# A change to a kernel

A Trainium2 kernel in raw Bass for eight cores. Each change is traced through the code before it is run; then its result is given, and at the end why.

## The inputs

From the reference program:

~~~python
kernel_name = 'mk_hybrid_d2_jaxref_1024_d737d4'
~~~

The reference program's inputs, by name, type and shape, before any split over the cores:

~~~text
L0_attn_a_x: float32 [8, 2048, 1024]
L0_attn_a_W_qkv: float32 [3072, 1024]
L0_attn_a_W_out: float32 [1024, 1024]
L0_attn_a_b_out: float32 [1024]
L0_attn_b_W_q: float32 [1024, 1024]
L0_attn_b_W_k: float32 [1024, 1024]
L0_attn_b_W_v: float32 [1024, 1024]
L0_attn_b_W_o: float32 [1024, 1024]
L0_attn_b_k_lod1: float32 [64, 2048]
L0_attn_b_v_lod1: float32 [64, 2048]
L0_attn_b_k_lod2: float32 [64, 2048]
L0_attn_b_v_lod2: float32 [64, 2048]
L0_ffn_w12: float32 [8, 2048, 1024]
L0_ffn_w3: float32 [8, 1024, 1024]
L0_ffn_shared_w1: float32 [4096, 1024]
L0_ffn_shared_w2: float32 [4096, 1024]
L0_ffn_shared_w3: float32 [1024, 4096]
L0_ffn_router_w: float32 [8, 1024]
L0_ffn_expert_bias: float32 [8]
L1_attn_a_W_DQ: float32 [1024, 32]
L1_attn_a_b_DQ: float32 [32]
L1_attn_a_W_UQ: float32 [32, 1024]
L1_attn_a_b_UQ: float32 [1024]
L1_attn_a_W_DKV: float32 [1024, 32]
L1_attn_a_b_DKV: float32 [32]
L1_attn_a_W_UK: float32 [32, 1024]
L1_attn_a_b_UK: float32 [1024]
L1_attn_a_W_UV: float32 [32, 1024]
L1_attn_a_b_UV: float32 [1024]
L1_attn_a_W_QR: float32 [32, 256]
L1_attn_a_b_QR: float32 [256]
L1_attn_a_W_KR: float32 [1024, 32]
L1_attn_a_b_KR: float32 [32]
L1_attn_a_W_O: float32 [1024, 1024]
L1_attn_a_b_O: float32 [1024]
L1_attn_b_Wq_w: float32 [1024, 1024]
L1_attn_b_Wq_b: float32 [1024]
L1_attn_b_Wk_w: float32 [1024, 1024]
L1_attn_b_Wk_b: float32 [1024]
L1_attn_b_Wv_w: float32 [1024, 1024]
L1_attn_b_Wv_b: float32 [1024]
L1_attn_b_Wo_w: float32 [1024, 1024]
L1_attn_b_Wo_b: float32 [1024]
L1_ffn_ln_gamma: float32 [1024]
L1_ffn_ln_beta: float32 [1024]
L1_ffn_mu: float32 [1024, 16, 16]
L1_ffn_scale: float32 [1]
L1_ffn_w1: float32 [16, 1024, 256]
L1_ffn_b1: float32 [16, 256]
L1_ffn_w2: float32 [16, 256, 1024]
L1_ffn_b2: float32 [16, 1024]
~~~

## The kernel

This version passes the check below. Parts that the changes do not touch are left out, as marked.

~~~python
import numpy as np
import ml_dtypes
from contextlib import ExitStack, contextmanager
import concourse.bass as bass
import concourse.mybir as mybir
from concourse.bass_utils import run_bass_kernel_spmd
F32 = mybir.dt.float32
BF16 = mybir.dt.bfloat16
AF = mybir.ActivationFunctionType
ALU = mybir.AluOpType
AX = mybir.AxisListType
BF = ml_dtypes.bfloat16
D = 1024
N = 2048
NT = N // 128
DC = D // 128
# ... lines 17 to 145 left out
class P:
# ... lines 147 to 155 left out
    def sem(self, name):
# ... lines 157 to 160 left out
    def put(self, eng, fn, inc, wait):
        w = []
        for it in wait:
            if it is None:
                continue
            self.sem(it[0])
            if self.passed[eng].get(it[0], 0) >= it[1]:
                continue
            self.passed[eng][it[0]] = it[1]
            w = [x for x in w if x[0] != it[0]] + [it]
        tok = None
        if inc:
            self.sem(inc)
            self.cnt[inc] += 16 if inc.startswith("D") else 1
            tok = (inc, self.cnt[inc])
        self.q[eng].append((fn, inc, w))
        return tok
    def mm(self, fn, wait=(), inc=True):
        return self.put("tensor", fn, "pe" if inc else None, wait)
    def ve(self, fn, wait=()):
        return self.put("vector", fn, "dve", wait)
    def sc(self, fn, wait=()):
        return self.put("scalar", fn, "act", wait)
    def po(self, fn, wait=()):
        return self.put("gpsimd", fn, "gp", wait)
    def _emit(self, eng, fn, inc, wait):
# ... lines 187 to 192 left out
        return self.put(eng, fn, inc, w + list(wait or []))
    def t(self, fn, wait=None):
        return self._emit("tensor", fn, "pe", wait)
    def v(self, fn, wait=None):
        return self._emit("vector", fn, "dve", wait)
    def s(self, fn, wait=None):
        return self._emit("scalar", fn, "act", wait)
    def g(self, fn, wait=None):
        return self._emit("gpsimd", fn, "gp", wait)
    def dma(self, fn, wait=None, q="sync", sem=None):
        return self._emit(q, fn, sem or ("Dsy" if q == "sync" else "Dgp"), wait)
# ... lines 204 to 207 left out
    def mmgroup(self, entries):
        last = None
        nn = len(entries)
        for i, (fn, w) in enumerate(entries):
            last = self.t(lambda e, fn=fn, i=i: fn(e, i == 0, i == nn - 1), wait=w)
        return last
    def group(self, fns, wait=()):
        nn = len(fns)
        tok = None
        for i, fn in enumerate(fns):
            tok = self.mm(lambda e, fn=fn, i=i: fn(e, i == 0, i == nn - 1),
                          wait if i == 0 else (), inc=(i == nn - 1))
        return tok
    def bar(self, engines=("tensor", "vector", "scalar", "gpsimd")):
        waits = [(s, cc) for s, cc in self.cnt.items() if cc > 0]
        for en in engines:
            self.put(en, None, None, waits)
# ... lines 225 to 228 left out
    def flush(self, blk):
        for en in ENGINES:
# ... lines 231 to 233 left out
            def runner(e, items=items):
                for fn, inc, waits in items:
                    ahead = waits if fn is None else waits[:-1]
# ... lines 237 to 258 left out
def _sbt(nc, name, shape, dt):
    _UNIQ[0] += 1
    return nc.sbuf_tensor(f"{name}_{_UNIQ[0]}", shape, dt)
# ... lines 262 to 264 left out
def make_ctx(nc, es, p, W, io_names):
    c = Ctx()
    c.nc, c.es, c.p, c.W = nc, es, p, W
    c.hbm = {}
    for name, arr in W.items():
        dt = BF16 if arr.dtype == BF else F32
        c.hbm[name] = nc.dram_tensor(name, list(arr.shape), dt, kind="ExternalInput").ap()
    for name, shape, kind in io_names:
        c.hbm[name] = nc.dram_tensor(name, shape, F32, kind=kind).ap()
    sb = lambda nm, sh, dt=F32: es.enter_context(_sbt(nc, "S_" + nm, sh, dt))
    c.sb = sb
    c.xT = [sb(f"xT{i}", [128, N]) for i in range(DC)]
    c.yT = [sb(f"yT{i}", [128, N], BF16) for i in range(DC)]
    c.ident = sb("ident", [128, 128], BF16)
    c.ones_col_bf = sb("ones_col_bf", [128, 1], BF16)
    c.ones_row_bf = sb("ones_row_bf", [1, 128], BF16)
    c.ones_bf = sb("ones_bf", [128, 128], BF16)
# ... lines 282 to 285 left out
    c.epscol = sb("epscol", [128, 1])
    return c
def load_consts(c):
# ... lines 289 to 293 left out
    for nm, dst in (("ident_bf", c.ident), ("ones_col_bf", c.ones_col_bf),
                    ("ones_row_bf", c.ones_row_bf)):
        tok = p.dma(lambda e, nm=nm, dst=dst: e.dma_start(out=dst[:], in_=c.hbm[nm]))
    p.dwait(tok)
    p.barall()
class Bank:
    def __init__(self, ap):
        self.ap = ap
# ... lines 302 to 385 stand in the diff
    for h in range(2):
        tok = c.p.put("gpsimd", lambda e, h=h: e.dma_start(
            out=dst[:, 4 * h:4 * h + 4, :], in_=src[:, 4 * h:4 * h + 4, col0:col0 + cols]),
            sem, wait)
    return tok
def emit_attn(c, cfg):
    p, nc = c.p, c.nc
    causal = cfg["causal"]
    scale = cfg["scale"]
    with scope(c) as ses:
        E = ses.enter_context
# ... lines 397 to 408 left out
        bank = [Bank(ps[:, 512 * i:512 * (i + 1)]) for i in range(8)]
# ... lines 410 to 416 left out
        w_t = {}
        def load_qk(pr, wait=()):
# ... lines 419 to 423 left out
        for j, nm in enumerate(("bq_col", "bk_col", "bout_col")):
# ... lines 425 to 429 left out
        ytok = {}
# ... lines 431 to 433 left out
        proj_banks = [bank[i] for i in (0, 1, 2, 3)]
        def nxt(banks):
            rot[0] += 1
            return banks[rot[0] % len(banks)]
# ... lines 438 to 452 left out
        def qk_block(pr, j, nb, b, wait=()):
            sl = slice(512 * nb, 512 * (nb + 1))
            w = wqk[pr % 2][j]
            for i in range(DC):
                tok = p.mm(lambda e, i=i: e.matmul(
                    b.ap, w[:, i, :], c.yT[i][:, sl], start=(i == 0), stop=(i == DC - 1)),
                    b.free + [ytok[nb][-1], w_t[pr][j]] if i == 0 else (), inc=(i == DC - 1))
                if i < DC - 1:
                    yield
            dst = qa[pr] if j == 0 else kt_[pr % 2]
            s = scale if j == 0 else 1.0
            if cfg.get("bq_col"):
                ev = p.ve(lambda e: e.tensor_scalar(
                    dst[:, sl], b.ap, bcols[:, 8 * j + pr:8 * j + pr + 1], s,
                    ALU.add, ALU.mult), [tok] + b_t + list(wait))
            else:
                ev = p.ve(lambda e: e.tensor_scalar_mul(dst[:, sl], b.ap, s),
                          [tok] + list(wait))
            b.free = [ev]
            qk_t[(pr, j, nb)] = ev
            qk_t[(pr, "mm")] = tok
            yield
# ... lines 475 to 477 left out
        def norm_bound(pr, banks):
            mx = []
            for j in range(2):
                for nb in range(4):
                    sl = slice(512 * nb, 512 * (nb + 1))
                    src = qa[pr] if j == 0 else kt_[pr % 2]
                    sq = p.ve(lambda e, src=src, sl=sl: e.tensor_mul(
# ... lines 485 to 492 left out
            m1 = p.ve(lambda e: e.tensor_reduce(nb_t[:, 0:1], nb_mx[:, 0:4], AX.X, ALU.max), [m])
            m2 = p.ve(lambda e: e.tensor_reduce(nb_t[:, 1:2], nb_mx[:, 4:8], AX.X, ALU.max), [m])
            m3 = p.ve(lambda e: e.tensor_mul(nb_t[:, 2:3], nb_t[:, 0:1], nb_t[:, 1:2]), [m2])
            l1 = p.sc(lambda e: e.activation(nb_t[:, 3:4], nb_t[:, 2:3], AF.Ln), [m3])
            l2 = p.sc(lambda e: e.activation(nb_t[:, 4:5], nb_t[:, 3:4], AF.Exp, scale=0.5),
                      [l1])
            nb_tok[pr] = p.ve(lambda e: e.tensor_scalar(
                nbias[pr % 2][:], nb_t[:, 4:5], -1.0, -2.0, ALU.mult, ALU.add),
                [l2, exp_last.get(pr - 2)])
            yield
        with scope(c) as les:
            L = ln_bufs(c, les.enter_context)
            if cfg.get("bv_row"):
# ... lines 506 to 524 stand in the diff
                    for i in range(DC):
                        sl = slice(512 * nb, 512 * (nb + 1))
                        L.done.append(p.po(lambda e, i=i, sl=sl: e.tensor_add(
                            c.xT[i][:, sl], c.xT[i][:, sl], c.yT[i][:, sl]),
                            [ytok[nb][i]]))
# ... lines 530 to 532 left out
        pt = [E(_sbt(nc, f"apt{i}", [128, 2, 512], BF16)) for i in range(3)]
# ... lines 534 to 541 left out
        for _ in norm_bound(0, fb):
# ... lines 543 to 574 left out
        for pr in range(8):
# ... lines 576 to 662 left out
    c.ytok = dt("mytok", [N, 1024], BF16)
# ... lines 664 to 667 left out
def moe_cast(c, n, wait=()):
    for _ in range(n):
# ... lines 670 to 673 left out
        rows = slice(128 * e8, 128 * e8 + 128)
        c.mw_t = c.p.put("gpsimd", lambda e, u=u, rows=rows: e.dma_start(
            out=c.mw[u][rows, :], in_=c.hbm["moe_u"][u, rows, :]), "Dmc", wait)
def emit_moe(c):
# ... lines 678 to 680 left out
    with scope(c) as ses:
        E = ses.enter_context
# ... lines 683 to 695 left out
        bank = [Bank(ps[:, 512 * i:512 * (i + 1)]) for i in range(8)]
        rot = [0]
        def nxt(banks):
            rot[0] += 1
            return banks[rot[0] % len(banks)]
        s12_t, s3_t = {}, {}
        def load_s12(k, wait=()):
            if k < 32:
                s12_t[k] = p.put("gpsimd", lambda e: e.dma_start(
                    out=sw12[k % 3][:], in_=c.hbm["moe_sw12_p"][k]), f"Dms{k % 3}", wait)
        def load_s3(u, wait=()):
            if u < 8:
                s3_t[u] = p.put("gpsimd", lambda e: e.dma_start(
                    out=sw3[u % 2][:], in_=c.hbm["moe_sw3_p"][u]), f"Dmt{u % 2}", wait)
# ... lines 710 to 715 left out
        for nm, dst in (("m_ltri", tri), ("m_idf", idf), ("m_tokid", tokid)):
            cst = p.put("sync", lambda e, nm=nm, dst=dst: e.dma_start(
                out=dst[:], in_=c.hbm[nm]), "Dmq", ())
        with scope(c) as les:
# ... lines 720 to 725 left out
            sc, sl_, m8, gt, eq, pre, mk, pm, i0, i1, cum, tot = (
# ... lines 727 to 729 left out
            ne, nt8, st = f32("mne", [8]), f32("mnt", [8]), f32("mst", [8])
# ... lines 731 to 735 left out
            for nm, dst in (("m_iota", iot), ("m_thr", thr16), ("m_pcol", pcol)):
                cst = p.put("sync", lambda e, nm=nm, dst=dst: e.dma_start(
                    out=dst[:], in_=c.hbm[nm]), "Dmq", ())
            zt = p.po(lambda e: e.memset(zero[:], 0.0))
            z_t = p.put("sync", lambda e: e.dma_start(
                out=c.slots.rearrange("(p i) two -> p (i two)", p=128), in_=zero[:]),
                "Dmz", [zt])
# ... lines 743 to 758 stand in the diff
                    b = nxt(bank[0:3])
                    tv = b.ap.bitcast(BF16)
                    w = list(b.free)
                    for i in range(DC):
                        mm = p.mm(lambda e, i=i, nt=nt, tv=tv: e.transpose(
# ... lines 764 to 775 left out
            V = lambda fn, w=(): p.ve(fn, w)
# ... lines 777 to 1044 left out
        for _ in range(26):
# ... lines 1046 to 1056 left out
        for _ in sh:
            pass
        p.barall()
def emit_l0b(c):
    p, nc = c.p, c.nc
    SC = 1.0 / 8.0
    with scope(c) as ses:
        E = ses.enter_context
# ... lines 1065 to 1081 left out
        bank = [Bank(ps[:, 512 * i:512 * (i + 1)]) for i in range(8)]
# ... lines 1083 to 1088 left out
        w_t = {}
        wv_t = {}
        def load_qk(pr, wait=()):
            w_t[pr] = [p.put("gpsimd", lambda e, j=j, k=k: e.dma_start(
                out=wqk[pr % 2][j], in_=c.hbm[f"l0b_w{k}_p"][pr]), f"Dw{k}{pr % 2}", wait)
                for j, k in enumerate("qk")]
        def load_v(g, wait=()):
            wv_t[g] = p.put("gpsimd", lambda e: e.dma_start(
                out=wv[g % 2], in_=c.hbm["l0b_wv_p"][g]), f"Dwv{g % 2}", wait)
# ... lines 1098 to 1107 left out
        ytok = {}
        rot = [0]
        def nxt(banks):
            rot[0] += 1
            return banks[rot[0] % len(banks)]
# ... lines 1113 to 1120 left out
        def v_tile(g, nt, b):
# ... lines 1122 to 1128 left out
            ev = p.sc(lambda e: e.activation(vt[g % 2][:, nt, :], b.ap[:, 0:256], AF.Copy),
                      [tok, av_last.get(2 * g - 3)])
            b.free = [ev]
            v_t[g] = ev
            v_mm[g] = tok
# ... lines 1134 to 1147 stand in the diff
            p.put("gpsimd", lambda e: e.dma_start(out=cos2, in_=c.hbm["rope_cos2"]), "Dl0",
                  ln_done + [spill_t])
            rope_t = p.put("gpsimd", lambda e: e.dma_start(out=sin2, in_=c.hbm["rope_sin2"]),
                           "Dl0", ())
            kl_t = p.put("gpsimd", lambda e: e.dma_start(out=kl2, in_=c.hbm["l0b_klod1gT2"]),
                         "Dl1", ())
        pt = [E(_sbt(nc, f"bpt{i}", [128, 2, 512], BF16)) for i in range(3)]
# ... lines 1155 to 1159 left out
        t1 = E(_sbt(nc, "bt1", [128, 512], F32))
# ... lines 1161 to 1167 left out
        def qk_block(pr, j, nb):
            sl = slice(512 * nb, 512 * (nb + 1))
            w = wqk[pr % 2][j]
            b = nxt(fb)
            for i in range(DC):
                tok = p.mm(lambda e, i=i, b=b: e.matmul(
                    b.ap, w[:, i, :], c.yT[i][:, sl], start=(i == 0), stop=(i == DC - 1)),
                    b.free + [ytok[nb][-1], w_t[pr][j]] if i == 0 else (), inc=(i == DC - 1))
                if i < DC - 1:
                    yield 1
            qk_t[(pr, "mm")] = tok
            dst = qa[pr] if j == 0 else kt_[pr % 2]
            s = SC if j == 0 else 1.0
            e1 = p.ve(lambda e, b=b: e.scalar_tensor_tensor(
                hs[:], b.ap, s, sin2[:, sl], ALU.mult, ALU.mult),
                [tok, rope_t, hs_free[0]] + ln_done)
            e2 = p.ve(lambda e, b=b: e.scalar_tensor_tensor(
                t1[:], b.ap, s, cos2[:, sl], ALU.mult, ALU.mult), [t1_free[0]])
            b.free = [e2]
            yield
            b = nxt(fb)
            pm = p.mm(lambda e, b=b: e.matmul(b.ap, pisb[:], hs[:], start=True, stop=True),
                      b.free + [e1, c_t])
            hs_free[0] = pm
            e3 = p.ve(lambda e, b=b: e.tensor_tensor(dst[:, sl], t1[:], b.ap, ALU.add),
                      [pm, e2] + ([s_last.get(pr - 2)] if j == 1 else []))
            b.free = [e3]
            t1_free[0] = e3
            qk_t[(pr, j, nb)] = e3
            yield
# ... lines 1198 to 1357 left out
        for _ in next_pair(0):
# ... lines 1359 to 1376 left out
        for pr in range(8):
# ... lines 1378 to 1485 left out
def emit_l1a(c):
    p, nc = c.p, c.nc
    SC = float(1.0 / np.sqrt(160.0))
    with scope(c) as ses:
        E = ses.enter_context
# ... lines 1491 to 1506 left out
        pt = [E(_sbt(nc, f"lpt{i}", [128, 2, 512], BF16)) for i in range(4)]
# ... lines 1508 to 1517 left out
        bank = [Bank(ps[:, 512 * i:512 * (i + 1)]) for i in range(8)]
        def cast_in(dst, name, sem):
            return p.put("gpsimd", lambda e: e.dma_start(out=dst, in_=c.hbm[name]), sem, ())
# ... lines 1521 to 1533 left out
        def nxt(banks):
            rot[0] += 1
            return banks[rot[0] % len(banks)]
        fb = [bank[6], bank[7]]
        sq_free = [None]
        def norm_max(src, rows, out, banks, wait):
            sq = p.ve(lambda e: e.tensor_mul(sqk[0:rows, :], src, src), wait + [sq_free[0]])
# ... lines 1541 to 1551 left out
        with scope(c) as les:
            L = ln_bufs(c, les.enter_context)
            ytok = {}
            def latents(nb):
                sl = slice(512 * nb, 512 * (nb + 1))
                b = bank[nb % 2]
                tok = p.group([lambda e, st, sp, i=i: e.matmul(
                    b.ap[0:96, :], wc[:, i, :], c.yT[i][:, sl], start=st, stop=sp)
                    for i in range(DC)], b.free + [ytok[nb][-1], wc_t])
                k_t[nb] = p.ve(lambda e: e.tensor_scalar(
                    ka[0:64, sl], b.ap[0:64, :], bc[0:64, 0:1], None, ALU.add),
                    [tok, bc_t, one_t])
                q_t[nb] = p.ve(lambda e: e.tensor_scalar(
                    cq[0:32, sl], b.ap[64:96, :], bc[64:96, 0:1], None, ALU.add), [tok])
                b.free = [q_t[nb]]
                km_t.append(norm_max(ka[0:65, sl], 65, mxk[:, nb:nb + 1],
                                     [bank[2], bank[3]], [k_t[nb]]))
                for j in range(4):
                    kt = 4 * nb + j
                    tb = bank[2 + j % 2]
                    tv = tb.ap.bitcast(BF16)[:, 0:32]
                    tr = p.mm(lambda e, tv=tv, kt=kt: e.transpose(
                        tv, ka[0:32, 128 * kt:128 * (kt + 1)], c.ident[0:32, 0:32]),
                        tb.free + [k_t[nb]])
# ... lines 1576 to 1589 stand in the diff
        nb_t = {}
        qc_free = [None, None]
        s_done = {}
        e_done = {}
        def prep(u):
# ... lines 1595 to 1597 left out
            mt = None
# ... lines 1599 to 1687 left out
        for _ in prep(0):
# ... lines 1689 to 1756 left out
def emit_smoe(c):
    p, nc = c.p, c.nc
    RING = 4
    with scope(c) as ses:
        E = ses.enter_context
        w1r = [E(_sbt(nc, f"sw1{i}", [128, DC, 256], BF16)) for i in range(RING)]
        w2r = [E(_sbt(nc, f"sw2{i}", [128, 2, 1024], BF16)) for i in range(RING)]
        mub = E(_sbt(nc, "smu", [128, DC, 256], BF16))
        gcol = E(_sbt(nc, "sgc", [128, 8], F32))
        bcol = E(_sbt(nc, "sbc", [128, 8], F32))
        scol = E(_sbt(nc, "ssc", [128, 1], F32))
        b1 = E(_sbt(nc, "sb1", [128, 2, 16], F32))
        xnt = E(_sbt(nc, "sxn", [128, NT, 1024], BF16))
        eT = E(_sbt(nc, "seT", [128, 2, N], BF16))
        combT = E(_sbt(nc, "scb", [128, 2, N], BF16))
        rnt = E(_sbt(nc, "srnt", [128, NT], F32))
        mt = E(_sbt(nc, "smt", [128, NT], F32))
        zt = E(_sbt(nc, "szt", [128, NT], F32))
        cx = [E(_sbt(nc, f"scx{i}", [128, 256], F32)) for i in range(2)]
        cn = [E(_sbt(nc, f"scn{i}", [128, 256], BF16)) for i in range(2)]
        one1 = E(_sbt(nc, "sone", [1, 1], F32))
        tiny = E(_sbt(nc, "stiny", [128, 4], F32))
        ps = E(_pst(nc, "sps", [128, 8 * 512], F32))
        bank = [Bank(ps[:, 512 * i:512 * (i + 1)]) for i in range(8)]
# ... lines 1781 to 1796 stand in the diff
        sm_t = p.dma(lambda e: e.dma_start(
            out=scol[:], in_=c.hbm["sm_scale"].broadcast_to([128, 1])))
        one_t = p.ve(lambda e: e.memset(one1[:], 1.0))
        rot = [0]
# ... lines 1801 to 1807 stand in the diff
            rnrep = les.enter_context(_sbt(nc, "srn", [128, 512], F32))
            sqm = [les.enter_context(_sbt(nc, f"ssq{i}", [128, 512], BF16)) for i in range(2)]
            rmu = les.enter_context(_sbt(nc, "srmu", [128, 256], F32))
            sq_free = [None, None]
            ytok = {}
            b = nxt(work)
            for i in range(DC):
                sq = p.ve(lambda e, i=i: e.tensor_mul(sqm[i % 2][:, 0:256], mub[:, i, :],
# ... lines 1816 to 1819 left out
            m1 = p.ve(lambda e, b=b: e.tensor_scalar_max(rmu[:], b.ap[:, 0:256], 1e-24), [mm])
            b.free = [m1]
            l1 = p.sc(lambda e: e.activation(rmu[:], rmu[:], AF.Ln), [m1])
# ... lines 1823 to 1828 left out
            cb_t = {}
            rn_free = [None]
            cx_free = [None, None]
            cn_free = [None, None]
            xn_t = {}
# ... lines 1834 to 1854 stand in the diff
                    w = tb.free + [yt[-1]]
                    for i in range(DC):
                        mm = p.mm(lambda e, i=i, nt=nt, tv=tv: e.transpose(
                            tv[:, 128 * i:128 * (i + 1)],
                            c.yT[i][:, 128 * nt:128 * (nt + 1)], c.ident[:]),
                            w, inc=(i == DC - 1))
                        w = ()
# ... lines 1862 to 1867 stand in the diff
                        b.ap, mub[:, i, 128 * a:128 * (a + 1)], c.yT[i][:, sl],
                        start=st, stop=sp) for i in range(DC)], b.free + [yt[-1], mu_ok])
# ... lines 1870 to 1875 stand in the diff
                    mm = p.mm(lambda e, j=j, b=b: e.matmul(
                        b.ap[:, j:j + 1], rnrep[0:1, 128 * j:128 * (j + 1)], one1[:],
                        start=True, stop=True), w, inc=(j == 3))
                    w = ()
                rt = p.ve(lambda e, b=b: e.tensor_copy(rnt[:, 4 * nb:4 * nb + 4], b.ap[:, 0:4]),
# ... lines 1881 to 1927 stand in the diff
        hb = [E(_sbt(nc, f"shb{i}", [128, 2, 4, 16], F32)) for i in range(2)]
        so = E(_sbt(nc, "sso", [128, 2, 1024], BF16))
        b2 = E(_sbt(nc, "sb2", [128, 1024], F32))
        hz_t = p.po(lambda e: e.memset(hT[:], 0.0), ln_done)
# ... lines 1932 to 1935 left out
        for a in range(2):
            m1 = p.ve(lambda e, a=a: e.tensor_reduce(tiny[:, a:a + 1], eT[:, a, :], AX.X, ALU.max),
# ... lines 1938 to 1940 left out
            ex = p.sc(lambda e, a=a: e.activation(eT[:, a, :], eT[:, a, :], AF.Exp,
                                                  bias=tiny[:, a:a + 1],
                                                  accum_out=tiny[:, 2 + a:3 + a]), [m2])
            rz = p.ve(lambda e, a=a: e.reciprocal(tiny[:, 2 + a:3 + a], tiny[:, 2 + a:3 + a]), [ex])
            nm = p.ve(lambda e, a=a: e.tensor_scalar_mul(eT[:, a, :], eT[:, a, :],
                                                         tiny[:, 2 + a:3 + a]), [rz])
        dt_t = None
        for q in range(4):
            tb = nxt(tsp)
            tv = tb.ap.bitcast(BF16).rearrange("p (n x) -> p n x", n=4)
# ... lines 1951 to 1961 left out
        si_t = None
        for dc in range(DC):
            b = nxt(work)
# ... lines 1965 to 1987 stand in the diff
                        w = []
            h2 = hb[q % 2]
            ad = p.ve(lambda e, q=q, hv=hv, h2=h2: e.tensor_tensor(
                h2[:], hv, b1[:, :, 4 * q:4 * q + 4].unsqueeze(3).broadcast_to([128, 2, 4, 16]),
                ALU.add), [mm, hb_free[q % 2], sm_t])
# ... lines 1993 to 2000 left out
            for n2 in range(2):
                b = sobank[a][n2]
                w = (b.free if q % 2 == 0 else []) + [gl]
                for k in range(4):
                    par, f = k // 2, k % 2
# ... lines 2006 to 2019 stand in the diff
                        w = []
                if q % 2 == 1:
                    so_t[a] = p.ve(lambda e, a=a, n2=n2, b=b: e.tensor_tensor(
                        so[:, a, 512 * n2:512 * (n2 + 1)], b.ap,
                        b2[:, 512 * n2:512 * (n2 + 1)], ALU.add), [mm, b2_t])
# ... lines 2025 to 2034 stand in the diff
            for dc in range(DC):
                b = nxt(ob)
                mm = p.group([lambda e, st, sp, a=a, dc=dc, sl=sl, b=b: e.matmul(
                    b.ap, so[:, a, 128 * dc:128 * (dc + 1)], combT[:, a, sl],
                    start=st, stop=sp) for a in range(2)], b.free + [so_t[0], so_t[1], cb_t[3]])
# ... lines 2040 to 2066 left out
def build_program(W, steps):
    nc = bass.Bass("TRN2", target_bir_lowering=False)
    with ExitStack() as es:
# ... lines 2070 to 2084 left out
        for i in range(DC):
            tok = p.dma(lambda e, i=i: e.dma_start(
                out=c.hbm["xout"][128 * i:128 * (i + 1), :], in_=c.xT[i][:]),
                wait=[("dve", p.cnt.get("dve", 0)), ("act", p.cnt.get("act", 0))])
# ... lines 2089 to 2092 left out
    _ = (inputs["L0_attn_b_v_lod1"], inputs["L0_attn_b_k_lod2"],
         inputs["L0_attn_b_v_lod2"])
# ... lines 2095 to 2106 left out
~~~

## The check

Each version is built for the chip and then run in the instruction-level simulator with its race detector on. The run must end, and the outputs must be finite and agree with the reference within bounds. A version can fail by a data race, a semaphore race, a deadlock, NaN or inf, wrong values, a read of memory that it has not written, or a refusal by the build. The simulator fills memory that was never written with NaN and refuses most reads of bytes that still belong to an earlier tile.

## Change 1, to the kernel above

~~~diff
--- before.py
+++ after.py
@@ -302,84 +302,101 @@
         self.free = []
 def ln_bufs(c, E, double=False):
     L = Ctx()
-    L.xb = [E(_sbt(c.nc, f"nxb{i}", [128, 512], BF16)) for i in range(4)]
-    L.sq = [E(_sbt(c.nc, f"nsq{i}", [128, 512], BF16)) for i in range(4)]
+    L.nb = 2 if double else 4
+    L.xb = [E(_sbt(c.nc, f"nxb{i}", [128, 512], BF16)) for i in range(L.nb)]
+    L.sq = [E(_sbt(c.nc, f"nsq{i}", [128, 512], BF16)) for i in range(L.nb)]
     L.nx = 2 if double else 3
     L.xm = [E(_sbt(c.nc, f"nxm{i}", [128, 512], F32)) for i in range(L.nx)]
-    L.mean = E(_sbt(c.nc, "nmean", [128, 512], F32))
+    L.mean = [E(_sbt(c.nc, f"nmean{i}", [128, 512], F32)) for i in range(2)]
     L.msq = E(_sbt(c.nc, "nmsq", [128, 512], F32))
     L.rs = E(_sbt(c.nc, "nrs", [128, 512], F32))
-    L.var = L.msq if double else L.rs
     L.double = double
-    L.xbfree = [None] * 4
-    L.sqfree = [None] * 4
-    L.xmfree = [None] * 3
-    L.meanfree = None
-    L.msqfree = None
-    L.rsfree = None
-    L.k = 0
-    L.kx = 0
     L.done = []
     return L
-def ln_stats(c, L, nb, bsum, bsq, xtok):
+def ln_blocks(c, L, banks, ytok, gcol=None, bcol=None, gtok=()):
     p = c.p
-    sl = slice(512 * nb, 512 * (nb + 1))
-    for i in range(DC):
-        r = L.k % 4
-        L.k += 1
-        cb = p.ve(lambda e, r=r, i=i: e.tensor_copy(L.xb[r][:], c.xT[i][:, sl]),
-                  [xtok, L.xbfree[r]])
-        sq = p.sc(lambda e, r=r, i=i: e.activation(L.sq[r][:], c.xT[i][:, sl], AF.Square),
-                  [xtok, L.sqfree[r]])
-        L.xbfree[r] = p.mm(lambda e, r=r, i=i: e.matmul(
-            bsum.ap, c.ones_bf[:], L.xb[r][:], start=(i == 0), stop=(i == DC - 1)),
-            [cb] + (bsum.free if i == 0 else []))
-        L.sqfree[r] = p.mm(lambda e, r=r, i=i: e.matmul(
-            bsq.ap, c.ones_bf[:], L.sq[r][:], start=(i == 0), stop=(i == DC - 1)),
-            [sq] + (bsq.free if i == 0 else []))
-        last = (L.xbfree[r], L.sqfree[r])
-    mean = p.ve(lambda e: e.tensor_scalar_mul(L.mean[:], bsum.ap, 1.0 / 1024.0),
-                [last[0], L.meanfree])
-    msq = p.sc(lambda e: e.activation(L.msq[:], L.mean[:], AF.Square), [mean, L.msqfree])
-    var = p.ve(lambda e: e.scalar_tensor_tensor(L.var[:], bsq.ap, 1.0 / 1024.0, L.msq[:],
-                                                ALU.mult, ALU.subtract),
-               [last[1], msq, L.rsfree])
-    bsum.free = [mean]
-    bsq.free = [var]
-    ln = p.sc(lambda e: e.activation(L.rs[:], L.var[:], AF.Ln, bias=c.epscol[:, 0:1]),
-              [var, L.rsfree])
-    rs = p.sc(lambda e: e.activation(L.rs[:], L.rs[:], AF.Exp, scale=-0.5), [ln])
-    if L.double:
-        a = p.ve(lambda e: e.tensor_mul(L.var[:], L.var[:], L.rs[:]), [rs])
-        a = p.ve(lambda e: e.tensor_mul(L.var[:], L.var[:], L.rs[:]), [a])
-        ln = p.sc(lambda e: e.activation(L.var[:], L.var[:], AF.Ln, bias=c.epscol[:, 0:1]), [a])
-        r2 = p.sc(lambda e: e.activation(L.var[:], L.var[:], AF.Exp, scale=-0.5), [ln])
-        rs = p.ve(lambda e: e.tensor_mul(L.rs[:], L.rs[:], L.var[:]), [r2])
-    L.msqfree = rs if L.double else var
-    return mean, rs
-def ln_norm(c, L, nb, stats, ytok, gcol=None, bcol=None, gtok=()):
-    p = c.p
-    mean, rs = stats
-    sl = slice(512 * nb, 512 * (nb + 1))
-    for i in range(DC):
-        r = L.kx % L.nx
-        L.kx += 1
-        sb = p.po(lambda e, r=r, i=i: e.tensor_sub(L.xm[r][:], c.xT[i][:, sl], L.mean[:]),
-                  [mean, L.xmfree[r]])
-        if gcol is None:
-            y = ym = p.ve(lambda e, r=r, i=i: e.tensor_mul(
-                c.yT[i][:, sl], L.xm[r][:], L.rs[:]), [sb, rs])
+    xbf, sqf, xmf = [None] * 4, [None] * 4, [None] * 3
+    mean_t, rs_t, mean_f = {}, {}, [None, None]
+    last_f = [None]
+    def sums(nb):
+        sl = slice(512 * nb, 512 * (nb + 1))
+        bsum, bsq = banks[nb % 2]
+        for i in range(DC):
+            r = i % L.nb
+            cb = p.ve(lambda e, r=r, i=i: e.tensor_copy(L.xb[r][:], c.xT[i][:, sl]), [xbf[r]])
+            sq = p.sc(lambda e, r=r, i=i: e.activation(L.sq[r][:], c.xT[i][:, sl], AF.Square),
+                      [sqf[r]])
+            xbf[r] = p.mm(lambda e, r=r, i=i: e.matmul(
+                bsum.ap, c.ones_bf[:], L.xb[r][:], start=(i == 0), stop=(i == DC - 1)),
+                [cb] + (bsum.free if i == 0 else []))
+            sqf[r] = p.mm(lambda e, r=r, i=i: e.matmul(
+                bsq.ap, c.ones_bf[:], L.sq[r][:], start=(i == 0), stop=(i == DC - 1)),
+                [sq] + (bsq.free if i == 0 else []))
+            m_sum, m_sq = xbf[r], sqf[r]
+            yield
+        m = L.mean[nb % 2]
+        mean = p.ve(lambda e: e.tensor_scalar_mul(m[:], bsum.ap, 1.0 / 1024.0),
+                    [m_sum, mean_f[nb % 2]])
+        mean_t[nb] = mean
+        yield
+        msq = p.sc(lambda e: e.activation(L.msq[:], m[:], AF.Square), [mean, last_f[0]])
+        v = L.msq if L.double else L.rs
+        var = p.ve(lambda e: e.scalar_tensor_tensor(v[:], bsq.ap, 1.0 / 1024.0, L.msq[:],
+                                                    ALU.mult, ALU.subtract),
+                   [m_sq, msq, last_f[0]])
+        bsq.free = [var]
+        yield
+        ln = p.sc(lambda e: e.activation(L.rs[:], v[:], AF.Ln, bias=c.epscol[:, 0:1]),
+                  [var, last_f[0]])
+        if not L.double:
+            rs = p.sc(lambda e: e.activation(bsum.ap, L.rs[:], AF.Exp, scale=-0.5), [ln, mean])
+            last_f[0] = rs
         else:
-            ym = p.ve(lambda e, r=r, i=i: e.tensor_mul(L.xm[r][:], L.xm[r][:], L.rs[:]),
-                      [sb, rs])
-            y = p.sc(lambda e, r=r, i=i: e.activation(
-                c.yT[i][:, sl], L.xm[r][:], AF.Identity, bias=bcol[:, i:i + 1],
-                scale=gcol[:, i:i + 1]), [ym] + list(gtok))
-        L.xmfree[r] = y
-        ytok.append(y)
-    L.meanfree = sb
-    L.rsfree = ym
-    L.done = [sb, y, rs, ym]
+            a = p.sc(lambda e: e.activation(L.rs[:], L.rs[:], AF.Exp, scale=-0.5), [ln])
+            yield
+            a = p.ve(lambda e: e.tensor_mul(L.msq[:], L.msq[:], L.rs[:]), [a])
+            a = p.ve(lambda e: e.tensor_mul(L.msq[:], L.msq[:], L.rs[:]), [a])
+            ln = p.sc(lambda e: e.activation(L.msq[:], L.msq[:], AF.Ln, bias=c.epscol[:, 0:1]),
+                      [a])
+            r2 = p.sc(lambda e: e.activation(L.msq[:], L.msq[:], AF.Exp, scale=-0.5), [ln])
+            yield
+            rs = p.ve(lambda e: e.tensor_mul(bsum.ap, L.rs[:], L.msq[:]), [r2, mean])
+            last_f[0] = rs
+        rs_t[nb] = rs
+        yield
+    kx = 0
+    for _ in sums(0):
+        yield None
+    for nb in range(4):
+        ahead = sums(nb + 1) if nb < 3 else iter(())
+        ytok[nb] = []
+        sl = slice(512 * nb, 512 * (nb + 1))
+        bsum, m = banks[nb % 2][0], L.mean[nb % 2]
+        for i in range(DC):
+            r = kx % L.nx
+            kx += 1
+            sb = p.po(lambda e, r=r, i=i, sl=sl, m=m: e.tensor_sub(
+                L.xm[r][:], c.xT[i][:, sl], m[:]), [mean_t[nb], xmf[r]])
+            if gcol is None:
+                y = ym = p.ve(lambda e, r=r, i=i, sl=sl, bsum=bsum: e.tensor_mul(
+                    c.yT[i][:, sl], L.xm[r][:], bsum.ap), [sb, rs_t[nb]])
+            else:
+                ym = p.ve(lambda e, r=r, bsum=bsum: e.tensor_mul(
+                    L.xm[r][:], L.xm[r][:], bsum.ap), [sb, rs_t[nb]])
+                y = p.sc(lambda e, r=r, i=i, sl=sl: e.activation(
+                    c.yT[i][:, sl], L.xm[r][:], AF.Identity, bias=bcol[:, i:i + 1],
+                    scale=gcol[:, i:i + 1]), [ym] + list(gtok))
+            xmf[r] = y
+            ytok[nb].append(y)
+            next(ahead, None)
+            next(ahead, None)
+            yield None
+        for _ in ahead:
+            pass
+        bsum.free = [ym]
+        mean_f[nb % 2] = sb
+        L.done = [sb, y, rs_t[nb], ym]
+        yield nb
 def load_wide(c, name, dst, col0, cols, sem, wait=()):
     src = c.hbm[name].rearrange("(i p) c -> p i c", p=128)
     tok = None
@@ -506,19 +523,13 @@
                 bv[0] = les.enter_context(_sbt(nc, "abv", [128, 1024], F32))
                 bv[1] = p.dma(lambda e: e.dma_start(
                     out=bv[0][:], in_=c.hbm[cfg["bv_row"]].broadcast_to([128, 1024])))
-            st = {}
-            for nb in range(5):
-                if nb < 4:
-                    st[nb] = ln_stats(c, L, nb, bank[4 + 2 * (nb % 2)], bank[5 + 2 * (nb % 2)],
-                                      None)
-                    ytok[nb] = []
-                    ln_norm(c, L, nb, st[nb], ytok[nb])
-                if nb > 0:
-                    for nt in range(4 * nb - 4, 4 * nb):
+            for nb in ln_blocks(c, L, [(bank[4], bank[5]), (bank[6], bank[7])], ytok):
+                if nb is not None:
+                    for nt in range(4 * nb, 4 * nb + 4):
                         for h in range(2):
                             tok = v_tile(nt, nxt(proj_banks), h)
                     for j in range(2):
-                        for _ in qk_block(0, j, nb - 1, nxt(proj_banks)):
+                        for _ in qk_block(0, j, nb, nxt(proj_banks)):
                             pass
             if cfg["add_y"]:
                 for nb in range(4):
@@ -743,16 +754,11 @@
             ytok = {}
             yst_t = [None, None]
             rb = bank[3]
-            for nb in range(5):
-                if nb < 4:
-                    s = ln_stats(c, L, nb, bank[4 + 2 * (nb % 2)], bank[5 + 2 * (nb % 2)],
-                                 None)
-                    ytok[nb] = []
-                    ln_norm(c, L, nb, s, ytok[nb])
-                if nb == 0:
+            for nb in ln_blocks(c, L, [(bank[4], bank[5]), (bank[6], bank[7])], ytok):
+                if nb is None:
                     continue
-                for nt in range(4 * nb - 4, 4 * nb):
-                    yt = ytok[nb - 1]
+                for nt in range(4 * nb, 4 * nb + 4):
+                    yt = ytok[nb]
                     r_mm = p.group([lambda e, s0, s1, i=i, nt=nt: e.matmul(
                         rb.ap[:, 8 * nt:8 * nt + 8], c.yT[i][:, 128 * nt:128 * (nt + 1)],
                         rsl[:, i, :], start=s0, stop=s1) for i in range(DC)], [yt[-1], r_t])
@@ -1134,14 +1140,9 @@
             yield
         with scope(c) as les:
             L = ln_bufs(c, les.enter_context)
-            for nb in range(5):
-                if nb < 4:
-                    st = ln_stats(c, L, nb, bank[4 + 2 * (nb % 2)], bank[5 + 2 * (nb % 2)],
-                                  None)
-                    ytok[nb] = []
-                    ln_norm(c, L, nb, st, ytok[nb])
-                if nb > 0:
-                    for nt in range(4 * nb - 4, 4 * nb):
+            for nb in ln_blocks(c, L, [(bank[4], bank[5]), (bank[6], bank[7])], ytok):
+                if nb is not None:
+                    for nt in range(4 * nb, 4 * nb + 4):
                         for _ in v_tile(0, nt, nxt(bank[0:4])):
                             pass
             ln_done = list(L.done)
@@ -1576,14 +1577,9 @@
                     v_t.append(p.ve(lambda e, tv=tv, kt=kt: e.tensor_copy(vl[:, kt, :], tv),
                                     [tr]))
                     tb.free = [v_t[-1]]
-            for nb in range(5):
-                if nb < 4:
-                    st = ln_stats(c, L, nb, bank[4 + 2 * (nb % 2)], bank[5 + 2 * (nb % 2)],
-                                  None)
-                    ytok[nb] = []
-                    ln_norm(c, L, nb, st, ytok[nb])
-                if nb > 0:
-                    latents(nb - 1)
+            for nb in ln_blocks(c, L, [(bank[4], bank[5]), (bank[6], bank[7])], ytok):
+                if nb is not None:
+                    latents(nb)
         km = p.ve(lambda e: e.tensor_reduce(mxk[:, 4:5], mxk[:, 0:4], AX.X, ALU.max),
                   km_t[-1:])
         qa_t = {}
@@ -1781,16 +1777,27 @@
         mu_t = p.put("gpsimd", lambda e: e.dma_start(out=mub[:], in_=c.hbm["sm_mu_p"]),
                      "Ds0", ())
         w_t = {}
-        w_free = {}
-        def load_expert(ex):
+        xflat = xnt[:].rearrange("p n x -> p (n x)")
+        w1x, w2x = {}, {}
+        for ex in range(16):
             r = ex % RING
-            w_t[ex] = [
-                p.put("gpsimd", lambda e: e.dma_start(out=w1r[r][:], in_=c.hbm["sm_w1_p"][ex]),
-                      f"Dsw1{r}", w_free.get(ex - RING, ())),
-                p.put("gpsimd", lambda e: e.dma_start(out=w2r[r][:], in_=c.hbm["sm_w2_p"][ex]),
-                      f"Dsw2{r}", ())]
-        for ex in range(RING):
-            load_expert(ex)
+            if ex // RING in (0, 3):
+                a1, a2 = w1r[r][:], w2r[r][:]
+            elif ex // RING == 1:
+                a1 = c.yT[2 * r][:].rearrange("p (i x) -> p i x", i=DC)
+                a2 = c.yT[2 * r + 1][:].rearrange("p (f x) -> p f x", f=2)
+            else:
+                a1 = xflat[:, 4096 * r:4096 * r + 2048].rearrange("p (i x) -> p i x", i=DC)
+                a2 = xflat[:, 4096 * r + 2048:4096 * (r + 1)].rearrange("p (f x) -> p f x", f=2)
+            w1x[ex], w2x[ex] = a1, a2
+        def load_four(q, wait=()):
+            for ex in range(4 * q, 4 * q + 4):
+                w_t[ex] = [
+                    p.put("gpsimd", lambda e, ex=ex: e.dma_start(
+                        out=w1x[ex], in_=c.hbm["sm_w1_p"][ex]), f"Dsw1{ex % RING}", wait),
+                    p.put("gpsimd", lambda e, ex=ex: e.dma_start(
+                        out=w2x[ex], in_=c.hbm["sm_w2_p"][ex]), f"Dsw2{ex % RING}", wait)]
+        load_four(0)
         for nm, dst in (("sm_gamma_col", gcol[:]), ("sm_beta_col", bcol[:]),
                         ("sm_b1_p", b1[:])):
             p.dma(lambda e, nm=nm, dst=dst: e.dma_start(out=dst, in_=c.hbm[nm]))
@@ -1801,7 +1808,7 @@
         def nxt(banks):
             rot[0] += 1
             return banks[rot[0] % len(banks)]
-        work = bank[3:6]
+        work = bank[4:6]
         tsp = bank[6:8]
         with scope(c) as les:
             L = ln_bufs(c, les.enter_context, double=True)
@@ -1834,21 +1841,18 @@
             def route(nb):
                 sl = slice(512 * nb, 512 * (nb + 1))
                 yt = ytok[nb]
-                b = bank[2]
-                w = list(b.free)
-                for i in range(DC):
-                    sq = p.ve(lambda e, i=i: e.tensor_mul(
-                        sqm[i % 2][:], c.yT[i][:, sl], c.yT[i][:, sl]), [yt[i], sq_free[i % 2]])
-                    sq_free[i % 2] = mm = p.mm(lambda e, i=i, b=b: e.matmul(
-                        b.ap, c.ones_bf[:], sqm[i % 2][:], start=(i == 0),
-                        stop=(i == DC - 1)), w + [sq])
-                    w = []
-                m1 = p.ve(lambda e, b=b: e.tensor_scalar_max(rnrep[:], b.ap, 1e-24),
-                          [mm, rn_free[0]])
-                b.free = [m1]
-                l1 = p.sc(lambda e: e.activation(rnrep[:], rnrep[:], AF.Ln), [m1])
-                rn = p.sc(lambda e: e.activation(rnrep[:], rnrep[:], AF.Exp, scale=-0.5), [l1])
+                lb = bank[2]
+                w0 = list(lb.free)
                 for j in range(4):
+                    for i in (2 * j, 2 * j + 1):
+                        sq = p.sc(lambda e, i=i: e.activation(
+                            sqm[i % 2][:], c.yT[i][:, sl], AF.Square), [yt[i], sq_free[i % 2]])
+                        sq_free[i % 2] = mm = p.mm(lambda e, i=i: e.matmul(
+                            lb.ap, c.ones_bf[:], sqm[i % 2][:], start=(i == 0),
+                            stop=(i == DC - 1)), w0 + [sq])
+                        w0 = []
+                    l_mm = mm
+                    yield
                     nt = 4 * nb + j
                     tb = nxt(tsp)
                     tv = tb.ap.bitcast(BF16)
@@ -1862,6 +1866,13 @@
                     xn_t[nt] = p.ve(lambda e, nt=nt, tv=tv: e.tensor_copy(xnt[:, nt, :], tv),
                                     [mm])
                     tb.free = [xn_t[nt]]
+                    yield
+                m1 = p.ve(lambda e: e.tensor_scalar_max(rnrep[:], lb.ap, 1e-24),
+                          [l_mm, rn_free[0]])
+                lb.free = [m1]
+                l1 = p.sc(lambda e: e.activation(rnrep[:], rnrep[:], AF.Ln), [m1])
+                rn = p.sc(lambda e: e.activation(rnrep[:], rnrep[:], AF.Exp, scale=-0.5), [l1])
+                yield
                 for a in range(2):
                     b = nxt(work)
                     mm = p.group([lambda e, st, sp, i=i, a=a, b=b: e.matmul(
@@ -1870,6 +1881,7 @@
                     log_t[(a, nb)] = p.ve(lambda e, a=a, b=b: e.tensor_tensor(
                         eT[:, a, sl], b.ap, rnrep[:], ALU.mult), [mm, rn])
                     b.free = [log_t[(a, nb)]]
+                    yield
                 b = nxt(work)
                 w = b.free + [rn, one_t]
                 for j in range(4):
@@ -1881,47 +1893,64 @@
                           [mm])
                 b.free = [rt]
                 rn_free[0] = mm
+                yield
                 tb = nxt(tsp)
                 tv = tb.ap.bitcast(BF16).rearrange("p (a x) -> p a x", a=2)
                 w2 = list(tb.free)
-                for j in range(4):
-                    nt = 4 * nb + j
-                    b = nxt(work)
-                    mm = p.group([lambda e, st, sp, i=i, nt=nt, b=b: e.matmul(
-                        b.ap[:, 0:256], c.yT[i][:, 128 * nt:128 * (nt + 1)], mub[:, i, :],
-                        start=st, stop=sp) for i in range(DC)], b.free)
-                    mx = p.ve(lambda e, nt=nt, b=b: e.tensor_reduce(
-                        mt[:, nt:nt + 1], b.ap[:, 0:256], AX.X, ALU.max), [mm])
-                    mn = p.ve(lambda e, nt=nt: e.scalar_tensor_tensor(
-                        mt[:, nt:nt + 1], mt[:, nt:nt + 1], -1.0, rnt[:, nt:nt + 1],
-                        ALU.mult, ALU.mult), [mx, rt])
-                    r = nt % 2
-                    ex = p.sc(lambda e, nt=nt, b=b, r=r: e.activation(
-                        cx[r][:], b.ap[:, 0:256], AF.Exp, bias=mt[:, nt:nt + 1],
-                        scale=rnt[:, nt:nt + 1], accum_out=zt[:, nt:nt + 1]),
-                        [mn, cx_free[r]])
-                    b.free = [ex]
-                    rz = p.ve(lambda e, nt=nt: e.reciprocal(zt[:, nt:nt + 1], zt[:, nt:nt + 1]),
-                              [ex])
-                    nm = p.ve(lambda e, nt=nt, r=r: e.tensor_scalar_mul(
-                        cn[r][:], cx[r][:], zt[:, nt:nt + 1]), [rz, cn_free[r]])
-                    cx_free[r] = nm
-                    for a in range(2):
-                        mm = p.mm(lambda e, a=a, j=j, r=r, tv=tv: e.transpose(
-                            tv[:, a, 128 * j:128 * (j + 1)], cn[r][:, 128 * a:128 * (a + 1)],
-                            c.ident[:]), w2 + [nm], inc=(a == 1))
-                        w2 = []
-                    cn_free[r] = mm
-                cb_t[nb] = p.ve(lambda e, tv=tv: e.tensor_copy(combT[:, :, sl], tv), [mm])
+                before = None
+                for j in range(5):
+                    if j < 4:
+                        nt = 4 * nb + j
+                        b = nxt(work)
+                        mm = p.group([lambda e, st, sp, i=i, nt=nt, b=b: e.matmul(
+                            b.ap[:, 0:256], c.yT[i][:, 128 * nt:128 * (nt + 1)], mub[:, i, :],
+                            start=st, stop=sp) for i in range(DC)], b.free)
+                        y_read[0] = mm
+                        mx = p.ve(lambda e, nt=nt, b=b: e.tensor_reduce(
+                            mt[:, nt:nt + 1], b.ap[:, 0:256], AX.X, ALU.max), [mm])
+                        mn = p.ve(lambda e, nt=nt: e.scalar_tensor_tensor(
+                            mt[:, nt:nt + 1], mt[:, nt:nt + 1], -1.0, rnt[:, nt:nt + 1],
+                            ALU.mult, ALU.mult), [mx, rt])
+                        r = nt % 2
+                        ex = p.sc(lambda e, nt=nt, b=b, r=r: e.activation(
+                            cx[r][:], b.ap[:, 0:256], AF.Exp, bias=mt[:, nt:nt + 1],
+                            scale=rnt[:, nt:nt + 1], accum_out=zt[:, nt:nt + 1]),
+                            [mn, cx_free[r]])
+                        b.free = [ex]
+                    if j > 0:
+                        pt, pr, pex = before
+                        rz = p.ve(lambda e, pt=pt: e.reciprocal(
+                            zt[:, pt:pt + 1], zt[:, pt:pt + 1]), [pex])
+                        nm = p.ve(lambda e, pt=pt, pr=pr: e.tensor_scalar_mul(
+                            cn[pr][:], cx[pr][:], zt[:, pt:pt + 1]), [rz, cn_free[pr]])
+                        cx_free[pr] = nm
+                        for a in range(2):
+                            mm = p.mm(lambda e, a=a, j=j - 1, pr=pr: e.transpose(
+                                tv[:, a, 128 * j:128 * (j + 1)],
+                                cn[pr][:, 128 * a:128 * (a + 1)], c.ident[:]),
+                                w2 + [nm], inc=(a == 1))
+                            w2 = []
+                        cn_free[pr] = mm
+                    if j < 4:
+                        before = (nt, r, ex)
+                    yield
+                cb_t[nb] = p.ve(lambda e: e.tensor_copy(combT[:, :, sl], tv), [mm])
                 tb.free = [cb_t[nb]]
-            for nb in range(5):
-                if nb < 4:
-                    st = ln_stats(c, L, nb, bank[0], bank[1], None)
-                    ytok[nb] = []
-                    ln_norm(c, L, nb, st, ytok[nb], gcol, bcol, [sm_t])
-                if nb > 0:
-                    route(nb - 1)
+            y_read = [None]
+            routing = iter(())
+            for nb in ln_blocks(c, L, [(bank[0], bank[1]), (bank[3], bank[1])], ytok, gcol,
+                                bcol, [sm_t]):
+                if nb is None:
+                    for _ in range(3):
+                        next(routing, None)
+                else:
+                    for _ in routing:
+                        pass
+                    routing = route(nb)
+            for _ in routing:
+                pass
             ln_done = L.done + [cb_t[3]]
+            load_four(1, [y_read[0]])
         dtok = E(_sbt(nc, "sdt", [128, NT, 256], BF16))
         siT = E(_sbt(nc, "ssi", [128, DC, 256], BF16))
         hT = E(_sbt(nc, "shT", [128, 2, 8, 4, 16], BF16))
@@ -1965,23 +1994,24 @@
             mm = p.group([lambda e, st, sp, dc=dc, nt=nt, b=b: e.matmul(
                 b.ap[:, 0:256], xnt[:, nt, 128 * dc:128 * (dc + 1)], dtok[:, nt, :],
                 start=st, stop=sp) for nt in range(NT)], b.free + [dt_t, xn_t[15]])
+            si_mm = mm
             si_t = p.ve(lambda e, dc=dc, b=b: e.tensor_copy(siT[:, dc, :], b.ap[:, 0:256]), [mm])
             b.free = [si_t]
         hbank = bank[6:8]
         sobank = [[bank[0], bank[1]], [bank[2], bank[3]]]
         hb_free = [None, None]
         so_t = [None, None]
+        load_four(2, [si_mm])
         for q in range(4):
             b = hbank[q % 2]
             hv = b.ap[:, 0:128].rearrange("p (f x s) -> p f x s", f=2, x=4)
             w = b.free + [si_t]
             for j in range(4):
                 ex = 4 * q + j
-                r = ex % RING
                 for f in range(2):
                     for i in range(DC):
-                        mm = p.mm(lambda e, i=i, j=j, f=f, r=r, ex=ex, hv=hv: e.matmul(
-                            hv[:, f, j, :], w1r[r][:, i, 128 * f:128 * (f + 1)],
+                        mm = p.mm(lambda e, i=i, j=j, f=f, ex=ex, hv=hv: e.matmul(
+                            hv[:, f, j, :], w1x[ex][:, i, 128 * f:128 * (f + 1)],
                             siT[:, i, 16 * ex:16 * (ex + 1)],
                             start=(i == 0), stop=(i == DC - 1)),
                             w + [w_t[ex][0]], inc=(i == DC - 1))
@@ -2006,14 +2036,13 @@
                     for x in range(2):
                         pr = 2 * q + x
                         ex = 2 * pr + par
-                        r = ex % RING
                         rows = 32 * (pr % 4)
-                        mm = p.mm(lambda e, b=b, rows=rows, f=f, pr=pr, par=par, r=r, n2=n2, k=k:
+                        mm = p.mm(lambda e, b=b, rows=rows, f=f, pr=pr, par=par, ex=ex, n2=n2, k=k:
                                   e.matmul(
                                       b.ap[rows:rows + 32, :],
                                       hT[:, f, pr, 2 * par:2 * par + 2, :].rearrange(
                                           "p y s -> p (y s)"),
-                                      w2r[r][:, f, 512 * n2:512 * (n2 + 1)],
+                                      w2x[ex][:, f, 512 * n2:512 * (n2 + 1)],
                                       start=(k == 0), stop=(k == 3),
                                       tile_position=(0, rows)),
                                   w + [w_t[ex][1]], inc=(k == 3 and x == 1))
@@ -2025,10 +2054,8 @@
                     b.free = [so_t[a]]
             if q == 1:
                 b2_t = load_b2(1, [so_t[0]])
-            for j in range(4):
-                w_free[4 * q + j] = [mm]
-            for ex in range(4 * q + RING, min(16, 4 * q + RING + 4)):
-                load_expert(ex)
+            if q == 0:
+                load_four(3, [mm])
         ob = bank[4:8]
         for nb in range(4):
             sl = slice(512 * nb, 512 * (nb + 1))
~~~

### Trace

**Step 1. Hunks in order.**
- `ln_bufs`: xb/sq rings of `L.nb` (2 when double), two `mean` tiles, no `L.var`.
- `ln_blocks` replaces `ln_stats` and `ln_norm`: a generator that emits `sums(nb+1)` between the normalisation steps of block nb, and writes the reciprocal deviation into PSUM `bsum.ap`.
- attn, moe, l0b, l1a: loops over `ln_blocks` with banks (4,5),(6,7).
- smoe loads: `load_expert` becomes `load_four(q, wait)`. Experts 4–7 go into `c.yT`, 8–11 into `xnt`, 0–3 and 12–15 into `w1r`/`w2r`. Semaphores are `Dsw1{ex % RING}` and `Dsw2{ex % RING}`.
- smoe: `work = bank[4:6]`; `route` becomes a generator, squares move to ScalarE, the combine loop is skewed by one; LN banks are (0,1),(3,1).
- After routing `load_four(1, [y_read[0]])`; after `siT` `load_four(2, [si_mm])`; after q == 0 `load_four(3, [mm])`. Matmuls read `w1x[ex]` and `w2x[ex]`.

**Step 2. Does `sums` reuse a bank or buffer too early?** Block 0: sums(0) runs in full. During block 0, sums(1) is pumped twice per i, 16 steps; it has 11 yields (13 when double), so it ends inside the block. sums(2) takes banks[0] during block 1; `bsum.free = [ym]` was set at the end of block 0, and ym is the last reader of the rs kept there. The mean tile waits `mean_f[nb % 2]`, the last GpSimd subtraction of block nb-2. L.msq and L.rs wait `last_f[0]`, the preceding rs. For the non-double case rs is an ACT write to bsum that waits `[ln, mean]`, so the DVE read of the sums is over. Ordered.

**Step 3. Operands.** `e.tensor_mul(L.xm, L.xm, bsum.ap)` has one PSUM input; the Trainium skill's PSUM page allows VectorE one tensor input from there. The writes to `bsum.ap` are fp32, the 4-byte dtype that page requires. GpSimd touches only xT, xm and mean, all SBUF. Legal.

**Step 4. Shared bsq in smoe.** bank[1] serves both pairs. sums(1)'s first bsq matmul waits `bsq.free = [var]` of sums(0), already emitted. The xb/sq rings have two slots and r = i % 2, each guarded by xbf/sqf across blocks. The last sums leaves free lists set for bank 0, 3 and 1, which `sobank` uses through `b.free`. Closed.

**Step 5. Late binding.** In `sums`, lambdas capture bsum, bsq, m, v and sl of one generator frame, never rebound. In the block loop sl, m and bsum are default arguments. In `route`, `cb_t`'s lambda captures `tv` late; the last assignment is the `"p (a x) -> p a x"` view, the one intended.

**Step 6. `route`, banks held across yields.** Only one route is alive: `for _ in routing: pass` drains the old one before `route(nb)` is made. lb = bank[2] accumulates over four j with transposes in banks 6/7 between; different banks, so no bits are cleared. In the combine loop tb stays open, and nothing else takes `tsp` meanwhile. work has two banks; each use sets `b.free` before the next `nxt(work)`: `[ex]` covers mx, as ex waits mn, which waits mx.

**Step 7. Skewed combine.** j = 0: group, ex, before = (nt0, 0, ex). j = 1: group on nt1, then rz/nm/transposes for nt0 at column 0. j = 2: ex waits `cx_free[0]`, nm of nt0, emitted at j = 1. j = 4: only nt3, whose transposes land at columns 384–511; mm is then the last transpose, and cb_t waits it. Each slot is written before it is read.

**Step 8. Squares on ScalarE.** sqm[i % 2] waits `sq_free[i % 2]`, a PE token from the preceding reader; the first values come from the mu loop, whose setting lines (1816–1819) are left out. yT is ready by `yt[i]`. Nothing printed contradicts the order.

**Step 9. Weight destinations.** yT tile: 2048 columns = 8·256 = 2·1024. xflat: 16·1024 = 16384 and r = 3 ends at 16384. In bounds. yT's last printed PE reader is the group kept in `y_read[0]`; the ACT squares precede through lb matmuls earlier on PE, and PE matmuls complete in program order. xnt's last reader is `si_mm`. For experts 12–15, mm of q = 0 follows every read of the ring slots. The bytes are guarded.

**Step 10. Are the load semaphores still separable?** Slot 0, Dsw10: ex 0 brings 16, ex 4 brings 32, ex 8 brings 48, ex 12 brings 64. Before the change, `load_expert(4)` waited `w_free[0]`, a matmul token from after the matmuls that waited `w_t[0]`; so ex 0's DMA had landed before ex 4's was issued. Now `load_four(1, [y_read[0]])` waits only a PE token. That group reads c.yT and mub and waits `b.free`; nothing in the printed chain waits Dsw10. The first printed wait is `w + [w_t[ex][0]]` in q = 0, after `load_four(1)` and also after `load_four(2, [si_mm])` have been queued.

**Step 11. Does queue order close that?** All are issued from gpsimd, but the Trainium skill's DMA page says that nothing orders DMAs across the 16 engines, and that a wait on a semaphore shared by two DMAs in flight can pass before the first has fully landed, because the later one's early engine completions fill the count. At q = 0, j = 0, PE waits Dsw10 >= 16 while increments of ex 0, ex 4 and ex 8 may all be pending: sixteen increments can be twelve of ex 0 and four of ex 4. The time between load 0 and load 1 is long, but no wait makes it an order. The same holds for Dsw11–13 and Dsw20–23, and at q = 1 for >= 32 with ex 8 and ex 12 issued.

**Step 12. Other loads on one semaphore.** `load_wide` puts two DMAs on one semaphore, but returns the last token, so the wait is on the full total and is unambiguous. The cos2/sin2 pair on "Dl0" waits through `rope_t`, also the total. Those shapes differ from waiting 16 with 48 possible.

**Step 13. Deadlock and space.** Every token comes from an earlier `put`, so the emission order is itself a valid schedule; no cycle. Space: one extra 2 KiB mean tile for plain LN; double LN falls by 4 KiB in xb/sq and gains 2 KiB. The totals cannot be formed from the printed lines.

**Step 14. Weighing.** The normalisation and routing rewrite orders its accesses. The expert loads do not keep one in-flight DMA per semaphore: removing `w_free` removed the only wait between ex and ex + 4. The race detector is expected to report the Dsw1 wait or increment as a semaphore race, whatever the timing. Wrong values would come only if a load really overtook, which the long gap makes unlikely. The forecast is a semaphore race; the remaining doubt is whether the detector treats one software queue as ordered.

Verdict before the run: it fails with a semaphore race (chance of passing: 24 in 100).

### Result

The version failed with a semaphore race.

~~~text
SemaphoreRace: PE (I-35145) waits for semaphore $142 Dsw10 >= 16, which can be met by Pool (I-34924) (incremented it to 16) and also by Pool (I-35649) (incremented it to 48): on hardware the wait may pass after either.
~~~

## Trying a fix

Step 10 found it, with step 11: PE's wait Dsw10 >= 16 is for expert 0, and the Pool increment to 48 is expert 8's. Each load has to wait for its predecessor's full count on its semaphore; `load_four` supplies that for both families without new semaphores.

~~~diff
--- before.py
+++ after.py
@@ -1793,9 +1793,12 @@
         def load_four(q, wait=()):
             for ex in range(4 * q, 4 * q + 4):
+                prev = w_t.get(ex - RING, [None, None])
                 w_t[ex] = [
                     p.put("gpsimd", lambda e, ex=ex: e.dma_start(
-                        out=w1x[ex], in_=c.hbm["sm_w1_p"][ex]), f"Dsw1{ex % RING}", wait),
+                        out=w1x[ex], in_=c.hbm["sm_w1_p"][ex]), f"Dsw1{ex % RING}",
+                        [prev[0]] + list(wait)),
                     p.put("gpsimd", lambda e, ex=ex: e.dma_start(
-                        out=w2x[ex], in_=c.hbm["sm_w2_p"][ex]), f"Dsw2{ex % RING}", wait)]
+                        out=w2x[ex], in_=c.hbm["sm_w2_p"][ex]), f"Dsw2{ex % RING}",
+                        [prev[1]] + list(wait))]
         load_four(0)
         for nm, dst in (("sm_gamma_col", gcol[:]), ("sm_beta_col", bcol[:]),
~~~

Pool now waits for 16, 32 and 48 before issuing the next load on a semaphore, so every later increment is ordered after those that PE's wait counts. The awaited loads depend only on earlier work, so no cycle arises, and no space or semaphore is added. The remaining risk is another fault in the normalisation or routing rewrite that this message hid; the trace found those accesses ordered. Chance of passing: 86 in 100.

The patched version passed the check.

The run confirms that making each load wait for its predecessor's full count removes the semaphore race, and that no second fault shows in the simulator; it was not run on a chip. The patch cures the fault and keeps the new destinations and the earlier issue. It gives up the overlap of successive loads on one semaphore: Pool holds, with everything queued behind it, until the previous load has landed. The printed code shows no other place to mend.

## Why change 1 failed

The rule comes from the message and the DMA page of the Trainium skill: where a wait asks for an earlier load's count alone, a later load on that semaphore must have its increments ordered after that wait, or after the increments that the wait counts.

The earlier kernel used the same semaphore names, but `w_free.get(ex - RING, ())` held expert 4 behind matmuls that had waited for expert 0.

A chip is exposed too: that page reports early completions of a later DMA filling such a wait while data was stale. For the reported wait the long gap between the loads of experts 0 and 4 makes it improbable. The load of expert 12 is queued right after q = 0, so that gap cannot be leaned on for the later waits. Neither case was run on a chip.

The trace in hindsight. The forecast before the change was run was right and by the real cause. Step 10 decided it, with step 11's counting argument, which was worked with expert 4 and named expert 8 among the pending loads.

Step 4 is false in "The last sums leaves free lists set for bank 0, 3 and 1": `sums` sets only `bsq.free`, bank 1; banks 0 and 3 get `bsum.free = [ym]` from the block loop.

The failing run settles step 14's doubt: the shared Pool queue did not count as order. The patched version's pass fits its finding that the normalisation and routing rewrite orders its accesses. Step 8 rested partly on left-out lines, and step 13 left the space totals unformed.

To carry over. When a change prefetches further ahead by replacing a buffer-reuse wait with another token, check that the new token still follows the previous load on the same semaphore, or a wait for it. New destinations, with waits for their last readers, make the bytes safe, not the count.
